# A change to a kernel

A Trainium2 kernel in Tile. Each change is traced through the code before it is run; then its result is given, and at the end why.

## The inputs

From the reference program:

~~~python
kernel_name = 'mk_cond_seq_d4_seqx_r4_95fc21'
~~~

The reference program's inputs, by name, type and shape:

~~~text
x: float32 [8, 512, 256]
itok_B_34_63: int32 [8]
fside_Bx16xSxS_0: float32 [8, 16, 512, 512]
itok_B_0_15: int32 [8]
condB_theta: float32 [8]
condB_phi: float32 [8]
mask_Bx1xSxS_bk0: bool [8, 1, 512, 512]
L0_cond_W_ada: float32 [256, 512]
L0_cond_b_ada: float32 [512]
L0_cond_Wq: float32 [256, 256]
L0_cond_bq: float32 [256]
L0_cond_Wk: float32 [256, 256]
L0_cond_bk: float32 [256]
L0_cond_Wv: float32 [256, 256]
L0_cond_bv: float32 [256]
L0_cond_Wo: float32 [256, 256]
L0_cond_bo: float32 [256]
L0_cond_W1: float32 [256, 1024]
L0_cond_b1: float32 [1024]
L0_cond_W2: float32 [1024, 256]
L0_cond_b2: float32 [256]
L0_cond_g2: float32 [256]
L0_cond_beta2: float32 [256]
L1_cond_down_W: float32 [64, 256]
L1_cond_down_b: float32 [64]
L1_cond_up_W: float32 [256, 64]
L1_cond_up_b: float32 [256]
L1_cond_expert_W: float32 [16, 64, 64]
L1_cond_expert_b: float32 [16, 64]
L1_cond_domain_emb: float32 [16, 64]
L1_cond_ln_gamma: float32 [256]
L1_cond_ln_beta: float32 [256]
L3_cond_down_W: float32 [64, 256]
L3_cond_down_b: float32 [64]
L3_cond_up_W: float32 [256, 64]
L3_cond_up_b: float32 [256]
L3_cond_expert_W: float32 [16, 64, 64]
L3_cond_expert_b: float32 [16, 64]
L3_cond_domain_emb: float32 [16, 64]
L3_cond_ln_gamma: float32 [256]
L3_cond_ln_beta: float32 [256]
~~~

## The kernel

This version passes the check below.

~~~python
from contextlib import ExitStack
import numpy as np
import concourse.bass as bass
import concourse.tile as tile
from concourse import mybir
from concourse.masks import make_identity
from concourse._compat import with_exitstack
F32 = mybir.dt.float32
BF16 = mybir.dt.bfloat16
I32 = mybir.dt.int32
U32 = mybir.dt.uint32
AF = mybir.ActivationFunctionType
ALU = mybir.AluOpType
AX = mybir.AxisListType
P = 128
B, S, D, H, HD, FF = 8, 512, 256, 16, 16, 1024
NT = S // P
NC = D // P
NG = H // 4
NF = FF // P
A, E = 64, 16
A1 = A + 1
AW = A + 2
EPS = 1e-5
MASKED = -1e30
ROUND = 12582912.0
TWO_PI_HI = 6.28125
TWO_PI_LO = 0.0019353071795864769
PI_IN = 3.1415925
C_BQ, C_BK, C_B1, C_G2, C_BETA2, C_DB, C_FREQ, N_COLS = 0, 4, 8, 16, 18, 20, 22, 23
R_ADA, R_BV, R_BO, R_B2, R_UPB, R_GAM, R_BET, N_ROWS = 0, 2, 3, 4, 5, 7, 9, 11
@with_exitstack
def conditioned_sequence_kernel(
    ctx: ExitStack,
    tc: tile.TileContext,
    x: bass.AP,
    bias: bass.AP,
    mask: bass.AP,
    steps: bass.AP,
    domain: bass.AP,
    angles: bass.AP,
    cols_in: bass.AP,
    rows_in: bass.AP,
    w_ada: bass.AP,
    w_q: bass.AP,
    w_k: bass.AP,
    w_v: bass.AP,
    w_o: bass.AP,
    w_1: bass.AP,
    w_2: bass.AP,
    down_w: bass.AP,
    up_w: bass.AP,
    experts: bass.AP,
    out: bass.AP,
):
    nc = tc.nc
    PSUM = bass.MemoryType.PSUM
    const = ctx.enter_context(tc.tile_pool(name="const", bufs=1))
    seq = ctx.enter_context(tc.tile_pool(name="seq", bufs=2))
    att = ctx.enter_context(tc.tile_pool(name="att", bufs=2))
    small = ctx.enter_context(tc.tile_pool(name="small", bufs=4))
    ps_sc = ctx.enter_context(tc.tile_pool(name="ps_sc", bufs=4, space=PSUM))
    ps_pt = ctx.enter_context(tc.tile_pool(name="ps_pt", bufs=2, space=PSUM))
    ps_bg = ctx.enter_context(tc.tile_pool(name="ps_bg", bufs=2, space=PSUM))
    ctx.enter_context(tc.manual_schedule(engines={mybir.EngineType.PE}))
    def load_x(b):
        res = seq.tile([P, NT, D], F32, tag="res", name=f"res_{b}", bufs=3)
        nc.sync.dma_start(res, x[b].rearrange("(t p) d -> p t d", p=P))
        return res
    def load_mask(b):
        m8 = seq.tile([P, NT, S], mybir.dt.uint8, tag="m8", name=f"m8_{b}", bufs=1)
        nc.sync.dma_start(m8, mask[b].rearrange("(t p) k -> p t k", p=P))
        return m8
    def load_bias(u):
        b, g, qt = u
        t = att.tile([P, 4, S], F32, tag="bias", name=f"bias_{b}_{g}_{qt}", bufs=2)
        nc.sync.dma_start(
            t,
            bias[b, 4 * g : 4 * g + 4, qt * P : (qt + 1) * P, :].rearrange("h p k -> p h k"),
        )
        return t
    cols = const.tile([P, N_COLS], F32, tag="cols", name="cols")
    nc.sync.dma_start(cols, cols_in)
    steps_i = const.tile([P, B], I32, tag="steps_i", name="steps_i")
    nc.sync.dma_start(steps_i, steps.partition_broadcast(P))
    ang = const.tile([P, 3 * B], F32, tag="ang", name="ang")
    nc.sync.dma_start(ang[:, B:], angles.partition_broadcast(P))
    dom_i = const.tile([A, B], I32, tag="dom_i", name="dom_i")
    nc.sync.dma_start(dom_i, domain.partition_broadcast(A))
    res_first = load_x(0)
    first = att.tile([P, 3, NC, 2 * D], F32, tag="pT", name="first_weights")
    nc.scalar.dma_start(first[:, 0], w_ada.rearrange("(c p) n -> p c n", p=P))
    nc.scalar.dma_start(first[:, 1], w_q.rearrange("(c p) n -> p c n", p=P))
    nc.scalar.dma_start(first[:, 2], w_k.rearrange("(c p) n -> p c n", p=P))
    b_ada = const.tile([B, 2, D], F32, tag="b_ada", name="b_ada")
    nc.sync.dma_start(
        b_ada.rearrange("p r d -> p (r d)"), rows_in[: 2 * D].partition_broadcast(B)
    )
    bqk2 = const.tile([P, 8], F32, tag="bqk2", name="bqk2")
    nc.gpsimd.memset(bqk2, 0.0)
    for j in range(4):
        nc.sync.dma_start(bqk2[32 * j + HD : 32 * j + 32, :], cols_in[32 * j : 32 * j + HD, 0:8])
    rows3 = const.tile([P, 3, D], F32, tag="rows3", name="rows3")
    nc.sync.dma_start(
        rows3.rearrange("p r d -> p (r d)"),
        rows_in[R_BV * D : (R_B2 + 1) * D].partition_broadcast(P),
    )
    wv = const.tile([P, NC, D], F32, tag="wv", name="wv")
    nc.scalar.dma_start(wv, w_v.rearrange("(c p) n -> p c n", p=P))
    m8_first = load_mask(0)
    wo = const.tile([P, NC, D], F32, tag="wo", name="wo")
    wo_rows = w_o.rearrange("(c m e) n -> m e c n", c=NC, e=32)
    for m in range(8):
        nc.scalar.dma_start(wo[HD * m : HD * (m + 1)], wo_rows[m, :HD])
    w1 = const.tile([P, NC, FF], F32, tag="w1", name="w1")
    nc.scalar.dma_start(w1, w_1.rearrange("(c p) n -> p c n", p=P))
    w2 = const.tile([P, NF, D], F32, tag="w2", name="w2")
    nc.scalar.dma_start(w2, w_2.rearrange("(c p) n -> p c n", p=P))
    rows4 = const.tile([P, 4, D], F32, tag="rows4", name="rows4")
    nc.scalar.dma_start(
        rows4.rearrange("p r d -> p (r d)"),
        rows_in[R_GAM * D : (R_BET + 2) * D].partition_broadcast(P),
    )
    wd = const.tile([P, 2, NC, A], F32, tag="wd", name="wd")
    nc.scalar.dma_start(wd, down_w.rearrange("l (c p) a -> p l c a", p=P))
    wu = const.tile([A1, 2, D], F32, tag="wu", name="wu")
    nc.scalar.dma_start(wu[:A], up_w.rearrange("l a d -> a l d"))
    nc.scalar.dma_start(
        wu[A:A1].rearrange("p l d -> p (l d)"), rows_in[None, R_UPB * D : (R_UPB + 2) * D]
    )
    ident = const.tile([P, P], F32, tag="ident", name="ident")
    make_identity(nc, ident)
    ident16 = const.tile([P, P], BF16, tag="ident16", name="ident16")
    nc.vector.tensor_copy(ident16, ident)
    neg_half = const.tile([P, NT], F32, tag="neg_half", name="neg_half")
    nc.gpsimd.memset(neg_half, -0.5)
    halves = const.tile([P, 2], F32, tag="halves", name="halves")
    id4 = ident.rearrange("p (j u d) -> p u j d", u=2, d=HD)
    for u in range(2):
        nc.vector.tensor_reduce(halves[:, u : u + 1], id4[:, u], AX.XY, ALU.add)
    nc.vector.tensor_scalar(halves, halves, 1.0 / float(np.sqrt(HD)), None, ALU.mult)
    bk = const.tile([P, NC], F32, tag="bk", name="bk")
    nc.vector.tensor_tensor(
        bk,
        cols[:, C_BK : C_BK + NG].rearrange("p (c u) -> p c u", u=2)[:, :, 0],
        bqk2[:, 4:8].rearrange("p (c u) -> p c u", u=2)[:, :, 1],
        ALU.add,
    )
    wq = const.tile([P, NC, NC, P], F32, tag="wq", name="wq")
    wk = const.tile([P, NC, NC, P], F32, tag="wk", name="wk")
    for n, w in ((1, wq), (2, wk)):
        for k in range(NC):
            for c in range(NC):
                src = first[:, n, k, c * 2 * P : (c + 1) * 2 * P]
                src = src.rearrange("p (u j e) -> p u j e", u=2, e=32)[:, :, :, :HD]
                dst = w[:, k, c, :].rearrange("p (j u d) -> p u j d", u=2, d=HD)
                nc.gpsimd.tensor_copy(dst, src)
    v_pads = []
    for i in range(2):
        v_pad = const.tile([P, NT, H, 32], F32, tag=f"v_pad{i}", name=f"v_pad{i}")
        nc.gpsimd.memset(v_pad, 0.0)
        nc.gpsimd.memset(v_pad[:, :, :, HD : HD + 1], 1.0)
        v_pads.append(v_pad)
    hids = []
    for l in range(2):
        hid = const.tile([A1, S], F32, tag=f"hid{l}", name=f"hid{l}")
        nc.gpsimd.memset(hid[A:A1, :], 1.0)
        hids.append(hid)
    BV, BO, B2 = 0, 1, 2
    def row_nt(t, r):
        return t[:, r : r + 1, :].to_broadcast([P, NT, D])
    nc.vector.tensor_scalar(b_ada[:, 0, :], b_ada[:, 0, :], 1.0, None, ALU.add)
    b1s = const.tile([P, NF], F32, tag="b1s", name="b1s")
    nc.vector.tensor_scalar(b1s, cols[:, C_B1 : C_B1 + NF], 0.851, None, ALU.mult)
    stepf = small.tile([P, B], F32, tag="stepf", name="stepf", bufs=1)
    nc.vector.tensor_copy(stepf, steps_i)
    nc.vector.tensor_scalar(
        ang[:, :B], stepf, 40.0, cols[:, C_FREQ : C_FREQ + 1], ALU.mult, ALU.mult
    )
    turns = small.tile([P, 3 * B], F32, tag="turns", name="turns", bufs=1)
    nc.vector.tensor_scalar(turns, ang, float(1.0 / (2.0 * np.pi)), None, ALU.mult)
    nc.vector.tensor_scalar(turns, turns, ROUND, ROUND, ALU.add, ALU.subtract)
    red = small.tile([P, 3 * B], F32, tag="red", name="red", bufs=1)
    nc.vector.scalar_tensor_tensor(red, turns, -TWO_PI_HI, ang, ALU.mult, ALU.add)
    nc.vector.scalar_tensor_tensor(red, turns, -TWO_PI_LO, red, ALU.mult, ALU.add)
    nc.vector.tensor_scalar(red, red, PI_IN, -PI_IN, ALU.min, ALU.max)
    sn = const.tile([P, 3 * B], F32, tag="sn", name="sn")
    nc.scalar.activation(sn, red, AF.Sin)
    cs = const.tile([P, 3 * B], F32, tag="cs", name="cs")
    nc.scalar.activation(cs, red, AF.Sin, scale=0.5)
    nc.vector.tensor_tensor(cs, cs, cs, ALU.mult)
    nc.vector.tensor_scalar(cs, cs, -2.0, 1.0, ALU.mult, ALU.add)
    emb = const.tile([P, NC, B], F32, tag="emb", name="emb")
    for c, t in enumerate((sn, cs)):
        sg = small.tile([P, B], F32, tag="sg", name=f"sg_{c}", bufs=2)
        nc.scalar.activation(sg, t[:, :B], AF.Sigmoid)
        nc.vector.tensor_tensor(emb[:, c, :], sg, t[:, :B], ALU.mult)
    ps = ps_bg.tile([B, 2 * D], F32, tag="bg", name="p_ada")
    for c in range(NC):
        nc.tensor.matmul(
            ps, emb[:, c, :], first[:, 0, c, :], start=(c == 0), stop=(c == NC - 1)
        )
    ada = const.tile([B, 2 * D], F32, tag="ada", name="ada")
    nc.vector.tensor_tensor(ada, ps, b_ada.rearrange("p r d -> p (r d)"), ALU.add)
    ada_rows = tc.dram_tile([B, 2 * D], F32, name="ada_rows")
    nc.sync.dma_start(ada_rows, ada)
    rc = const.tile([P, B, 4], F32, tag="rc", name="rc")
    rs = const.tile([P, B, 4], F32, tag="rs", name="rs")
    for j in range(2):
        a = slice((j + 1) * B, (j + 2) * B)
        for i in range(2):
            nc.vector.tensor_copy(rc[:, :, 2 * j + i], cs[:, a])
        nc.vector.tensor_copy(rs[:, :, 2 * j], sn[:, a])
        nc.vector.tensor_scalar(rs[:, :, 2 * j + 1], sn[:, a], -1.0, None, ALU.mult)
    def layernorm(dst, src, name):
        st = small.tile([P, NT, 6], F32, tag="st", name=f"st_{name}", bufs=2)
        mv = small.tile([P, NT, 2], F32, tag="mv", name=f"mv_{name}", bufs=2)
        for t in range(NT):
            nc.vector.bn_stats(st[:, t, :], src[:, t, :])
            nc.vector.bn_aggr(mv[:, t, :], st[:, t, :])
        rstd = small.tile([P, NT], F32, tag="rstd", name=f"rstd_{name}", bufs=2)
        nc.gpsimd.tensor_scalar(rstd, mv[:, :, 1], EPS, 1.0, ALU.add, ALU.mult)
        nc.gpsimd.tensor_tensor(rstd, rstd, neg_half, ALU.pow)
        for t in range(NT):
            nc.vector.tensor_scalar(
                dst[:, t, :], src[:, t, :], mv[:, t, 0:1], rstd[:, t : t + 1],
                ALU.subtract, ALU.mult,
            )
    def transposed(dst, src, name, scale=None, shift=None):
        for c in range(NC):
            ps = ps_bg.tile([P, S], F32, tag="bg", name=f"pT_{name}_{c}")
            for t in range(NT):
                nc.tensor.transpose(
                    ps[:, t * P : (t + 1) * P], src[:, t, c * P : (c + 1) * P], ident
                )
            if scale is None:
                nc.scalar.copy(dst[:, c, :], ps)
            else:
                nc.vector.tensor_scalar(
                    dst[:, c, :], ps, cols[:, scale + c : scale + c + 1],
                    cols[:, shift + c : shift + c + 1], ALU.mult, ALU.add,
                )
            yield 0.44, (1 if c == NC - 1 else 0)
    def new_xT(name):
        return seq.tile([P, NC, S], F32, tag="xT", name=f"xT_{name}", bufs=2)
    def token_matmuls(name, pairs, width, done):
        for t2 in range(NT // 2):
            ps = ps_bg.tile([P, 2, width], F32, tag="bg", name=f"p_{name}_{t2}")
            cost = 0.0
            for i in range(2):
                terms = pairs(2 * t2 + i)
                for n, (lhsT, rhs) in enumerate(terms):
                    nc.tensor.matmul(
                        ps[:, i, :], lhsT, rhs, start=(n == 0), stop=(n == len(terms) - 1)
                    )
                    cost += 0.43
            done(slice(2 * t2, 2 * t2 + 2), ps)
            yield cost, 0
    state = {}
    def prepare(b, res=None, m8=None):
        res = load_x(b) if res is None else res
        m8 = load_mask(b) if m8 is None else m8
        mod = seq.tile([P, 2, D], F32, tag="mod", name=f"mod_{b}", bufs=1)
        nc.sync.dma_start(
            mod.rearrange("p r d -> p (r d)"), ada_rows[b].partition_broadcast(P)
        )
        neg = seq.tile([P, NT, S], BF16, tag="neg", name=f"neg_{b}")
        nc.vector.tensor_scalar(neg, m8, MASKED, None, ALU.mult)
        yield 0.0, 1
        layernorm(res, res, f"in_{b}")
        yield 0.0, 1
        nc.gpsimd.tensor_tensor(
            res, res, mod[:, 0:1, :].to_broadcast([P, NT, D]), ALU.mult
        )
        nc.gpsimd.tensor_tensor(res, res, mod[:, 1:2, :].to_broadcast([P, NT, D]), ALU.add)
        yield 0.0, 6
        xT = new_xT(f"in_{b}")
        yield from transposed(xT, res, f"in_{b}")
        nc.gpsimd.tensor_tensor(res, res, row_nt(rows3, BO), ALU.add)
        qz = seq.tile([P, 2, NC, S], F32, tag="qz", name=f"qz_{b}")
        kT = seq.tile([P, NC, S], F32, tag="kT", name=f"kT_{b}")
        for c in range(NC):
            ps = ps_bg.tile([P, S], F32, tag="bg", name=f"p_q_{b}_{c}")
            for k in range(NC):
                nc.tensor.matmul(
                    ps, wq[:, k, c, :], xT[:, k, :], start=(k == 0), stop=(k == NC - 1)
                )
            for u in range(2):
                bcol = cols[:, C_BQ + 2 * c : C_BQ + 2 * c + 1] if u == 0 else (
                    bqk2[:, 2 * c + 1 : 2 * c + 2]
                )
                nc.vector.tensor_scalar(
                    qz[:, u, c, :], ps, bcol, halves[:, u : u + 1], ALU.add, ALU.mult
                )
            yield 1.72, 0
            ps = ps_bg.tile([P, S], F32, tag="bg", name=f"p_k_{b}_{c}")
            for k in range(NC):
                nc.tensor.matmul(
                    ps, wk[:, k, c, :], xT[:, k, :], start=(k == 0), stop=(k == NC - 1)
                )
            nc.scalar.activation(kT[:, c, :], ps, AF.Identity, bias=bk[:, c : c + 1])
            yield 1.72, 0
        v_pad = v_pads[b % 2]
        bv = rows3[:, BV, :].rearrange("p (h d) -> p h d", h=H)
        def add_bv(ts, ps):
            for i in range(2):
                nc.vector.tensor_tensor(
                    v_pad[:, ts.start + i, :, :HD],
                    ps[:, i, :].rearrange("p (h d) -> p h d", h=H), bv, ALU.add,
                )
        yield from token_matmuls(
            f"v_{b}",
            lambda t: [(xT[:, c, t * P : (t + 1) * P], wv[:, c, :]) for c in range(NC)],
            D, add_bv,
        )
        state[b] = (res, neg, qz, kT, v_pad)
    def scores(u, bias_t):
        b, g, qt = u
        c, par = divmod(g, 2)
        _, neg, qz, kT, _ = state[b]
        n = f"{b}_{g}_{qt}"
        qs = slice(qt * P, (qt + 1) * P)
        tiles = []
        for j in range(4):
            sc = ps_sc.tile([P, S], F32, tag="sc", name=f"sc_{n}_{j}")
            nc.tensor.matmul(sc, ident16, neg[:, qt, :], start=True, stop=False)
            tiles.append(sc)
        for j in range(4):
            strip = slice(32 * j, 32 * j + 32)
            nc.tensor.matmul(
                tiles[j], qz[strip, par, c, qs], kT[strip, c, :], start=False, stop=True
            )
        low = small.tile([P, 4], F32, tag="low", name=f"low_{n}")
        dif = []
        for j in range(4):
            d = att.tile([P, S], F32, tag="dif", name=f"dif_{n}_{j}", bufs=8)
            nc.vector.tensor_tensor_reduce(
                d, tiles[j], bias_t[:, j, :], -1.0, 3.0e38, ALU.add, ALU.min, low[:, j : j + 1]
            )
            nc.gpsimd.tensor_scalar(d, d, -1.0, low[:, j : j + 1], ALU.mult, ALU.add)
            dif.append(d)
        return dif
    def turned(u, dif, pT, heads):
        b, g, qt = u
        qs = slice((qt % 2) * P, (qt % 2 + 1) * P)
        for j in heads:
            ps = ps_pt.tile([P, NT, P], F32, tag="pt", name=f"pt_{b}_{g}_{qt}_{j}")
            for kc in range(NT):
                nc.tensor.transpose(ps[:, kc, :], dif[j][:, kc * P : (kc + 1) * P], ident)
            nc.scalar.activation(pT[:, :, j, qs], ps, AF.Exp)
    def values(u, pT):
        b, g, qt = u
        half = qt // 2
        v_pad = state[b][4]
        n = f"{b}_{g}_{half}"
        if g == 0 and half == 0:
            live[b] = seq.tile([P, NT, H, HD], F32, tag="ctx", name=f"ctx_{b}", bufs=1)
        pv = ps_bg.tile([P, 2 * P], F32, tag="bg", name=f"pv_{n}")
        for kc in range(NT):
            for j in range(4):
                nc.tensor.matmul(
                    pv[32 * j : 32 * j + 32, :], v_pad[:, kc, 4 * g + j, :], pT[:, kc, j, :],
                    start=(kc == 0), stop=(kc == NT - 1),
                )
        sb = small.tile([P, 2 * P], F32, tag="pvs", name=f"pvs_{n}", bufs=2)
        nc.scalar.copy(sb, pv)
        return sb
    def normalised(u, sb):
        b, g, qt = u
        half = qt // 2
        n = f"{b}_{g}_{half}"
        ps = ps_bg.tile([P, 2, 4, 32], F32, tag="bg", name=f"pc_{n}")
        for i in range(2):
            nc.tensor.transpose(
                ps[:, i].rearrange("p j e -> p (j e)"), sb[:, i * P : (i + 1) * P], ident
            )
        inv = small.tile([P, 2, 4], F32, tag="inv", name=f"inv_{n}", bufs=2)
        nc.vector.reciprocal(inv, ps[:, :, :, HD])
        nc.vector.tensor_tensor(
            live[b][:, 2 * half : 2 * half + 2, 4 * g : 4 * g + 4, :], ps[:, :, :, :HD],
            inv.unsqueeze(3).to_broadcast([P, 2, 4, HD]), ALU.mult,
        )
    live = {}
    def project(b, res):
        c_rows = live.pop(b).rearrange("p t h d -> p t (h d)")
        cT = new_xT(f"ctx_{b}")
        yield from transposed(cT, c_rows, f"ctx_{b}")
        def add(ts, ps):
            nc.vector.tensor_tensor(res[:, ts, :], ps, res[:, ts, :], ALU.add)
        yield from token_matmuls(
            f"o_{b}",
            lambda t: [(cT[:, c, t * P : (t + 1) * P], wo[:, c, :]) for c in range(NC)],
            D, add,
        )
    def feed_forward(b, res):
        hat = seq.tile([P, NT, D], F32, tag="tmp", name=f"hat_{b}", bufs=1)
        layernorm(hat, res, f"ff_{b}")
        nc.gpsimd.tensor_tensor(res, res, row_nt(rows3, B2), ALU.add)
        yield 0.0, 4
        hT = new_xT(f"ff_{b}")
        yield from transposed(hT, hat, f"ff_{b}", C_G2, C_BETA2)
        for half in range(2):
            hs = slice(half * 2 * P, (half + 1) * 2 * P)
            gT = seq.tile([P, NF, 2 * P], F32, tag="gT", name=f"gT_{b}_{half}", bufs=1)
            for f2 in range(NF // 2):
                ps = ps_bg.tile([P, 2, 2 * P], F32, tag="bg", name=f"p_h_{b}_{half}_{f2}")
                sg = seq.tile([P, 2, 2 * P], F32, tag="sig", name=f"sig_{b}_{half}_{f2}", bufs=1)
                for i in range(2):
                    f = 2 * f2 + i
                    for c in range(NC):
                        nc.tensor.matmul(
                            ps[:, i, :], w1[:, c, f * P : (f + 1) * P], hT[:, c, hs],
                            start=(c == 0), stop=(c == NC - 1),
                        )
                for i in range(2):
                    f = 2 * f2 + i
                    nc.scalar.activation(
                        sg[:, i, :], ps[:, i, :], AF.Tanh, bias=b1s[:, f : f + 1], scale=0.851
                    )
                nc.gpsimd.tensor_scalar(sg, sg, 0.5, 0.5, ALU.mult, ALU.add)
                for i in range(2):
                    f = 2 * f2 + i
                    nc.vector.scalar_tensor_tensor(
                        gT[:, f, :], ps[:, i, :], cols[:, C_B1 + f : C_B1 + f + 1], sg[:, i, :],
                        ALU.add, ALU.mult,
                    )
                yield 1.72, 0
            yield 0.0, 1
            ps = ps_bg.tile([P, 2, D], F32, tag="bg", name=f"p_f_{b}_{half}")
            for i in range(2):
                for f in range(NF):
                    nc.tensor.matmul(
                        ps[:, i, :], gT[:, f, i * P : (i + 1) * P], w2[:, f, :],
                        start=(f == 0), stop=(f == NF - 1),
                    )
                    if f % 4 == 3:
                        yield 1.72, 0
            ts = slice(2 * half, 2 * half + 2)
            nc.vector.tensor_tensor(res[:, ts, :], ps, res[:, ts, :], ALU.add)
        yield 0.0, 1
    def adapter(b, l, res):
        xT = new_xT(f"ad{l}_{b}")
        yield from transposed(xT, res, f"ad{l}_{b}")
        ps = ps_bg.tile([A1, D], F32, tag="bg", name=f"p_eu{l}_{b}")
        nc.tensor.matmul(ps, ewT[l][:, b, :], wu[:, l, :], start=True, stop=True)
        eu = seq.tile([A1, D], F32, tag="eu", name=f"eu{l}_{b}", bufs=1)
        nc.vector.tensor_copy(eu, ps)
        ps = ps_bg.tile([A, S], F32, tag="bg", name=f"p_d{l}_{b}")
        for c in range(NC):
            nc.tensor.matmul(ps, wd[:, l, c, :], xT[:, c, :], start=(c == 0), stop=(c == NC - 1))
        hid = hids[l]
        nc.scalar.activation(hid[:A, :], ps, AF.Gelu, bias=cols[:A, C_DB + l : C_DB + l + 1])
        yield 2.15, 2
        def add(ts, ps):
            nc.vector.tensor_tensor(res[:, ts, :], ps, res[:, ts, :], ALU.add)
        yield from token_matmuls(
            f"u{l}_{b}", lambda t: [(hid[:, t * P : (t + 1) * P], eu)], D, add
        )
        layernorm(res, res, f"ad{l}_{b}")
        nc.gpsimd.tensor_tensor(res, res, row_nt(rows4, l), ALU.mult)
        nc.gpsimd.tensor_tensor(res, res, row_nt(rows4, 2 + l), ALU.add)
        yield 0.0, 1
    def rotate(b, res):
        tmp = seq.tile([P, NT, D], F32, tag="tmp", name=f"rot_{b}", bufs=1)
        n4 = NT * D // 4
        xv = res.rearrange("p t (g e) -> p (t g) e", e=4)
        tv = tmp.rearrange("p t (g e) -> p (t g) e", e=4)
        xs = res.rearrange("p t (g u v) -> p (t g) u v", u=2, v=2)
        tsw = tmp.rearrange("p t (g u v) -> p (t g) u v", u=2, v=2)
        rs2 = rs[:, b : b + 1, :].rearrange("p o (u v) -> p o u v", v=2)
        for v in range(2):
            nc.gpsimd.tensor_tensor(
                tsw[:, :, :, v], xs[:, :, :, 1 - v],
                rs2[:, :, :, v].to_broadcast([P, n4, 2]), ALU.mult,
            )
        nc.gpsimd.tensor_tensor(xv, xv, rc[:, b : b + 1, :].to_broadcast([P, n4, 4]), ALU.mult)
        nc.gpsimd.tensor_tensor(xv, xv, tv, ALU.add)
        yield 0.0, 10
    def finish(b):
        res = state[b][0]
        yield from project(b, res)
        yield from feed_forward(b, res)
        yield from adapter(b, 0, res)
        yield from rotate(b, res)
        yield from adapter(b, 1, res)
        nc.gpsimd.dma_start(out[b].rearrange("(t p) d -> p t d", p=P), res)
    ewT = []
    def gather_experts():
        domf = small.tile([A, B], F32, tag="domf", name="domf", bufs=1)
        nc.vector.tensor_copy(domf, dom_i)
        clip = small.tile([A, B], F32, tag="clip", name="clip", bufs=1)
        nc.vector.tensor_scalar(clip, domf, 0.0, float(E - 1), ALU.max, ALU.min)
        valid = const.tile([A, B], F32, tag="valid", name="valid")
        nc.vector.tensor_tensor(valid, domf, clip, ALU.is_equal)
        invalid = const.tile([A, B], F32, tag="invalid", name="invalid")
        nc.vector.tensor_scalar(invalid, valid, -1.0, 1.0, ALU.mult, ALU.add)
        part_i = small.tile([A, 1], I32, tag="part_i", name="part_i", bufs=1)
        nc.gpsimd.iota(part_i, pattern=[[0, 1]], base=0, channel_multiplier=1)
        part = small.tile([A, 1], F32, tag="part", name="part", bufs=1)
        nc.vector.tensor_copy(part, part_i)
        offs = const.tile([A, B], U32, tag="offs", name="offs")
        nc.vector.tensor_scalar(offs, clip, float(A), part, ALU.mult, ALU.add)
        for l in range(2):
            raw = seq.tile([A, B, AW], F32, tag="tmp", name=f"ew{l}", bufs=1)
            for b in range(B):
                nc.gpsimd.indirect_dma_start(
                    out=raw[:, b, :],
                    out_offset=None,
                    in_=experts[l],
                    in_offset=bass.IndirectOffsetOnAxis(ap=offs[:, b : b + 1], axis=0),
                )
            w = raw[:, :, :A]
            nc.vector.tensor_tensor(w, w, valid.unsqueeze(2).to_broadcast([A, B, A]), ALU.mult)
            keep = seq.tile([A, B, A], F32, tag="sig", name=f"keep{l}", bufs=1)
            for b in range(B):
                nc.vector.tensor_scalar(
                    keep[:, b, :], ident[:A, :A], invalid[:, b : b + 1], None, ALU.mult
                )
            nc.vector.tensor_tensor(w, w, keep, ALU.add)
            t = const.tile([A1, B, A1], F32, tag=f"ewT{l}", name=f"ewT{l}")
            nc.gpsimd.memset(t[A:A1], 0.0)
            nc.gpsimd.memset(t[A:A1, :, A:A1], 1.0)
            nc.vector.tensor_tensor(raw[:, :, A], raw[:, :, A], valid, ALU.mult)
            nc.vector.tensor_tensor(t[:A, :, A], raw[:, :, A], raw[:, :, A + 1], ALU.add)
            ps = ps_bg.tile([A, B, A], F32, tag="bg", name=f"p_ew{l}")
            for b in range(B):
                nc.tensor.transpose(ps[:, b, :], raw[:, b, :A], ident[:A, :A])
            nc.vector.tensor_copy(t[:A, :, :A], ps)
            ewT.append(t)
            yield 0.9, 6
    class Others:
        def __init__(self, gens, per_slot):
            self.gens = [[g, 0] for g in gens]
            self.per_slot, self.slot, self.due, self.put = per_slot, 0, 0.0, 0.0
        def fill(self):
            self.slot += 1
            self.due += self.per_slot
            while self.put < self.due:
                for entry in self.gens:
                    if entry[1] <= self.slot:
                        break
                else:
                    return
                got = next(entry[0], None)
                if got is None:
                    self.gens.remove(entry)
                else:
                    self.put += got[0]
                    entry[1] = self.slot + got[1]
        def flush(self):
            while self.gens:
                entry = self.gens[0]
                if next(entry[0], None) is None:
                    self.gens.remove(entry)
    for _ in prepare(0, res_first, m8_first):
        pass
    units = [(b, g, qt) for b in range(B) for g in range(NG) for qt in range(NT)]
    per_batch = NG * NT
    other = Others([prepare(1), gather_experts()], 0.9)
    difs, pTs, sums = {}, {}, {}
    for n in range(len(units) + 4):
        u = units[n] if n < len(units) else None
        if u is not None:
            if n and n % per_batch == 0:
                other.flush()
            difs[n] = scores(u, load_bias(u))
        other.fill()
        if 0 <= n - 1 < len(units):
            b, g, qt = units[n - 1]
            if qt % 2 == 0:
                pTs[(b, g, qt // 2)] = att.tile(
                    [P, NT, 4, 2 * P], F32, tag="pT", name=f"pT_{b}_{g}_{qt // 2}"
                )
            pT = pTs[(b, g, qt // 2)]
            turned(units[n - 1], difs[n - 1], pT, (0, 1))
        other.fill()
        if 0 <= n - 1 < len(units):
            turned(units[n - 1], difs.pop(n - 1), pT, (2, 3))
        other.fill()
        m = n - 2
        if 0 <= m < len(units) and units[m][2] % 2 == 1:
            b, g, qt = units[m]
            sums[m] = values(units[m], pTs.pop((b, g, qt // 2)))
        m = n - 3
        if 0 <= m < len(units) and units[m][2] % 2 == 1:
            normalised(units[m], sums.pop(m))
            if (m + 1) % per_batch == 0:
                b = units[m][0]
                other.flush()
                other = Others([finish(b)] + ([prepare(b + 2)] if b + 2 < B else []), 1.05)
        other.fill()
    other.flush()
def _laid_out(i):
    f = np.float32
    asf = {k: np.asarray(v) for k, v in i.items()}
    def heads_padded(w):
        p = np.zeros((w.shape[0], H, 32), f)
        p[:, :, :HD] = w.reshape(w.shape[0], H, HD)
        return p.reshape(w.shape[0], H * 32)
    def as_cols(v):
        return v.reshape(-1, P).T
    def padded(v):
        p = np.zeros((P, 1), f)
        p[: v.shape[0], 0] = v
        return p
    L0 = {k[8:]: v for k, v in asf.items() if k.startswith("L0_cond_")}
    Ls = [
        {k[8:]: v for k, v in asf.items() if k.startswith(f"L{n}_cond_")} for n in (1, 3)
    ]
    half = D // 2
    freqs = np.exp(np.arange(half, dtype=f) * f(-np.log(10000.0) / (half - 1))).astype(f)
    cols = np.concatenate(
        [
            as_cols(heads_padded(L0["bq"][None])[0]),
            as_cols(heads_padded(L0["bk"][None])[0]),
            as_cols(L0["b1"]),
            as_cols(L0["g2"]),
            as_cols(L0["beta2"]),
            padded(Ls[0]["down_b"]),
            padded(Ls[1]["down_b"]),
            freqs[:, None],
        ],
        axis=1,
    )
    rows = np.concatenate(
        [L0["b_ada"], L0["bv"], L0["bo"], L0["b2"]]
        + [L[k] for k in ("up_b", "ln_gamma", "ln_beta") for L in Ls]
    )
    experts = []
    for L in Ls:
        t = np.concatenate(
            [
                L["expert_W"].transpose(0, 2, 1),
                L["expert_b"][:, :, None],
                L["domain_emb"][:, :, None],
            ],
            axis=2,
        )
        experts.append(t.reshape(E * A, AW))
    return {
        "x": asf["x"],
        "bias": asf["fside_Bx16xSxS_0"],
        "mask": asf["mask_Bx1xSxS_bk0"].reshape(B, S, S),
        "steps": asf["itok_B_34_63"],
        "domain": asf["itok_B_0_15"],
        "angles": np.concatenate([asf["condB_theta"], asf["condB_phi"]]),
        "cols": cols,
        "rows": rows,
        "w_ada": L0["W_ada"],
        "w_q": heads_padded(L0["Wq"]),
        "w_k": heads_padded(L0["Wk"]),
        "w_v": L0["Wv"],
        "w_o": heads_padded(L0["Wo"].T).T,
        "w_1": L0["W1"],
        "w_2": L0["W2"],
        "down_w": np.stack([L["down_W"].T for L in Ls]),
        "up_w": np.stack([L["up_W"].T for L in Ls]),
        "experts0": experts[0],
        "experts1": experts[1],
    }
def kernel(**inputs):
    import concourse.bacc as bacc
    from concourse.bass_utils import run_bass_kernel_spmd
    nc = bacc.Bacc("TRN2", target_bir_lowering=False, num_devices=1)
    arrays, args = {}, {}
    for name, a in _laid_out(inputs).items():
        a = np.ascontiguousarray(a)
        arrays[f"in_{name}"] = a
        args[name] = nc.dram_tensor(
            f"in_{name}", a.shape, mybir.dt.from_np(a.dtype), kind="ExternalInput"
        ).ap()
    out = nc.dram_tensor("out", (B, S, D), F32, kind="ExternalOutput").ap()
    experts = [args.pop("experts0"), args.pop("experts1")]
    with tile.TileContext(nc) as tc:
        conditioned_sequence_kernel(tc, *args.values(), experts, out)
    r = run_bass_kernel_spmd(nc, [arrays], core_ids=[0])
    return r.results[0]["out"]
~~~

## The check

Each version is built for the chip and then run in the instruction-level simulator with its race detector on. The run must end, and the outputs must be finite and agree with the reference within bounds. A version can fail by a data race, a semaphore race, a deadlock, NaN or inf, wrong values, a read of memory that it has not written, or a refusal by the build. The simulator fills memory that was never written with NaN and refuses most reads of bytes that still belong to an earlier tile. Tile gives a tile its slot at its first write; tiles of one tag take their slots in the order in which the code first writes them, while other ready work may be reordered; a deadlock over slots is found when the kernel is built. The race detector takes semaphore waits and drains, with what follows from them, as order. Queue order serves between TensorE's matmuls and transposes, except in the row-tile case below; on another engine it does not order a compute instruction's write after an earlier compute instruction's read, whatever the distance. It also counts as data races, when nothing orders them, two engines on one PSUM bank and 32-partition quadrant, reads included; two matmuls from different row tiles of one tiling mode into one bank and quadrant; and two Pool instructions in which different Q7 cores both read or both write the same 16 partitions, the cores being counted from each operand's start partition. A wait on an engine's compute instruction covers its earlier compute instructions. Most reads of SBUF or PSUM bytes last written under another tensor's name are refused, padding included.

## Change 1, to the kernel above

~~~diff
--- before.py
+++ after.py
@@ -18,6 +18,7 @@
 NC = D // P
 NG = H // 4
 NF = FF // P
+NK = S // 32
 A, E = 64, 16
 A1 = A + 1
 AW = A + 2
@@ -60,8 +61,7 @@
     att = ctx.enter_context(tc.tile_pool(name="att", bufs=2))
     small = ctx.enter_context(tc.tile_pool(name="small", bufs=4))
     ps_sc = ctx.enter_context(tc.tile_pool(name="ps_sc", bufs=4, space=PSUM))
-    ps_pt = ctx.enter_context(tc.tile_pool(name="ps_pt", bufs=2, space=PSUM))
-    ps_bg = ctx.enter_context(tc.tile_pool(name="ps_bg", bufs=2, space=PSUM))
+    ps_bg = ctx.enter_context(tc.tile_pool(name="ps_bg", bufs=4, space=PSUM))
     ctx.enter_context(tc.manual_schedule(engines={mybir.EngineType.PE}))
     def load_x(b):
         res = seq.tile([P, NT, D], F32, tag="res", name=f"res_{b}", bufs=3)
@@ -88,11 +88,11 @@
     dom_i = const.tile([A, B], I32, tag="dom_i", name="dom_i")
     nc.sync.dma_start(dom_i, domain.partition_broadcast(A))
     res_first = load_x(0)
-    first = att.tile([P, 3, NC, 2 * D], F32, tag="pT", name="first_weights")
+    first = att.tile([P, 3, NC, 2 * D], F32, tag="pT", name="first_weights", bufs=3)
     nc.scalar.dma_start(first[:, 0], w_ada.rearrange("(c p) n -> p c n", p=P))
     nc.scalar.dma_start(first[:, 1], w_q.rearrange("(c p) n -> p c n", p=P))
     nc.scalar.dma_start(first[:, 2], w_k.rearrange("(c p) n -> p c n", p=P))
-    b_ada = const.tile([B, 2, D], F32, tag="b_ada", name="b_ada")
+    b_ada = seq.tile([B, 2, D], F32, tag="sig", name="b_ada", bufs=1)
     nc.sync.dma_start(
         b_ada.rearrange("p r d -> p (r d)"), rows_in[: 2 * D].partition_broadcast(B)
     )
@@ -155,17 +155,19 @@
                 src = src.rearrange("p (u j e) -> p u j e", u=2, e=32)[:, :, :, :HD]
                 dst = w[:, k, c, :].rearrange("p (j u d) -> p u j d", u=2, d=HD)
                 nc.gpsimd.tensor_copy(dst, src)
-    v_pads = []
+    v_reps = []
     for i in range(2):
-        v_pad = const.tile([P, NT, H, 32], F32, tag=f"v_pad{i}", name=f"v_pad{i}")
-        nc.gpsimd.memset(v_pad, 0.0)
-        nc.gpsimd.memset(v_pad[:, :, :, HD : HD + 1], 1.0)
-        v_pads.append(v_pad)
-    hids = []
-    for l in range(2):
-        hid = const.tile([A1, S], F32, tag=f"hid{l}", name=f"hid{l}")
-        nc.gpsimd.memset(hid[A:A1, :], 1.0)
-        hids.append(hid)
+        v_rep = const.tile([P, NK, HD + 1, 4], F32, tag=f"v_rep{i}", name=f"v_rep{i}")
+        nc.gpsimd.memset(v_rep[:, :, HD, :], 1.0)
+        v_reps.append(v_rep)
+    hid = const.tile([A1, S], F32, tag="hid", name="hid")
+    nc.gpsimd.memset(hid[A:A1, :], 1.0)
+    bqh = const.tile([P, 2, NC], F32, tag="bqh", name="bqh")
+    for u, src in enumerate((cols[:, C_BQ : C_BQ + NG], bqk2[:, :4])):
+        nc.vector.tensor_scalar(
+            bqh[:, u], src.rearrange("p (c u) -> p c u", u=2)[:, :, u], halves[:, u : u + 1],
+            None, ALU.mult,
+        )
     BV, BO, B2 = 0, 1, 2
     def row_nt(t, r):
         return t[:, r : r + 1, :].to_broadcast([P, NT, D])
@@ -200,7 +202,7 @@
         nc.tensor.matmul(
             ps, emb[:, c, :], first[:, 0, c, :], start=(c == 0), stop=(c == NC - 1)
         )
-    ada = const.tile([B, 2 * D], F32, tag="ada", name="ada")
+    ada = seq.tile([B, 2 * D], F32, tag="vc", name="ada", bufs=1)
     nc.vector.tensor_tensor(ada, ps, b_ada.rearrange("p r d -> p (r d)"), ALU.add)
     ada_rows = tc.dram_tile([B, 2 * D], F32, name="ada_rows")
     nc.sync.dma_start(ada_rows, ada)
@@ -222,7 +224,7 @@
         nc.gpsimd.tensor_scalar(rstd, mv[:, :, 1], EPS, 1.0, ALU.add, ALU.mult)
         nc.gpsimd.tensor_tensor(rstd, rstd, neg_half, ALU.pow)
         for t in range(NT):
-            nc.vector.tensor_scalar(
+            nc.gpsimd.tensor_scalar(
                 dst[:, t, :], src[:, t, :], mv[:, t, 0:1], rstd[:, t : t + 1],
                 ALU.subtract, ALU.mult,
             )
@@ -236,9 +238,9 @@
             if scale is None:
                 nc.scalar.copy(dst[:, c, :], ps)
             else:
-                nc.vector.tensor_scalar(
-                    dst[:, c, :], ps, cols[:, scale + c : scale + c + 1],
-                    cols[:, shift + c : shift + c + 1], ALU.mult, ALU.add,
+                nc.scalar.activation(
+                    dst[:, c, :], ps, AF.Identity, bias=cols[:, shift + c : shift + c + 1],
+                    scale=cols[:, scale + c : scale + c + 1],
                 )
             yield 0.44, (1 if c == NC - 1 else 0)
     def new_xT(name):
@@ -256,7 +258,11 @@
                     cost += 0.43
             done(slice(2 * t2, 2 * t2 + 2), ps)
             yield cost, 0
-    state = {}
+    state, masks, negs = {}, {}, {}
+    def negative(b, qt):
+        t = seq.tile([P, S], BF16, tag=f"neg{qt}", name=f"neg_{b}_{qt}", bufs=1)
+        nc.gpsimd.tensor_scalar(t, masks[b][:, qt, :], MASKED, None, ALU.mult)
+        negs[(b, qt)] = t
     def prepare(b, res=None, m8=None):
         res = load_x(b) if res is None else res
         m8 = load_mask(b) if m8 is None else m8
@@ -264,8 +270,7 @@
         nc.sync.dma_start(
             mod.rearrange("p r d -> p (r d)"), ada_rows[b].partition_broadcast(P)
         )
-        neg = seq.tile([P, NT, S], BF16, tag="neg", name=f"neg_{b}")
-        nc.vector.tensor_scalar(neg, m8, MASKED, None, ALU.mult)
+        masks[b] = m8
         yield 0.0, 1
         layernorm(res, res, f"in_{b}")
         yield 0.0, 1
@@ -286,11 +291,9 @@
                     ps, wq[:, k, c, :], xT[:, k, :], start=(k == 0), stop=(k == NC - 1)
                 )
             for u in range(2):
-                bcol = cols[:, C_BQ + 2 * c : C_BQ + 2 * c + 1] if u == 0 else (
-                    bqk2[:, 2 * c + 1 : 2 * c + 2]
-                )
-                nc.vector.tensor_scalar(
-                    qz[:, u, c, :], ps, bcol, halves[:, u : u + 1], ALU.add, ALU.mult
+                nc.scalar.activation(
+                    qz[:, u, c, :], ps, AF.Identity, bias=bqh[:, u, c : c + 1],
+                    scale=halves[:, u : u + 1],
                 )
             yield 1.72, 0
             ps = ps_bg.tile([P, S], F32, tag="bg", name=f"p_k_{b}_{c}")
@@ -300,30 +303,44 @@
                 )
             nc.scalar.activation(kT[:, c, :], ps, AF.Identity, bias=bk[:, c : c + 1])
             yield 1.72, 0
-        v_pad = v_pads[b % 2]
-        bv = rows3[:, BV, :].rearrange("p (h d) -> p h d", h=H)
+        bv = rows3[:, BV, :].rearrange("p (g j d) -> p g d j", g=NG, j=4)
+        v_rows = tc.dram_tile([S, D], F32, name=f"v_rows_{b}")
         def add_bv(ts, ps):
+            vc = seq.tile([P, 2, NG, HD, 4], F32, tag="vc", name=f"vc_{b}_{ts.start}", bufs=1)
             for i in range(2):
                 nc.vector.tensor_tensor(
-                    v_pad[:, ts.start + i, :, :HD],
-                    ps[:, i, :].rearrange("p (h d) -> p h d", h=H), bv, ALU.add,
+                    vc[:, i], ps[:, i, :].rearrange("p (g j d) -> p g d j", g=NG, j=4), bv,
+                    ALU.add,
                 )
+            nc.sync.dma_start(
+                v_rows.rearrange("(t p) f -> p t f", p=P)[:, ts, :],
+                vc.rearrange("p t g d j -> p t (g d j)"),
+            )
         yield from token_matmuls(
             f"v_{b}",
             lambda t: [(xT[:, c, t * P : (t + 1) * P], wv[:, c, :]) for c in range(NC)],
             D, add_bv,
         )
-        state[b] = (res, neg, qz, kT, v_pad)
+        state[b] = (res, v_rows, qz, kT)
+    def load_values(b, g):
+        v_rep = v_reps[(b * NG + g) % 2]
+        src = state[b][1].rearrange("(m k) (g f) -> k m g f", k=32, g=NG)
+        for a in range(4):
+            nc.sync.dma_start(
+                v_rep[32 * a : 32 * a + 32, :, :HD, :].rearrange("p m d j -> p m (d j)"),
+                src[:, :, g, :],
+            )
+        return v_rep
     def scores(u, bias_t):
         b, g, qt = u
         c, par = divmod(g, 2)
-        _, neg, qz, kT, _ = state[b]
+        _, _, qz, kT = state[b]
         n = f"{b}_{g}_{qt}"
         qs = slice(qt * P, (qt + 1) * P)
         tiles = []
         for j in range(4):
             sc = ps_sc.tile([P, S], F32, tag="sc", name=f"sc_{n}_{j}")
-            nc.tensor.matmul(sc, ident16, neg[:, qt, :], start=True, stop=False)
+            nc.tensor.matmul(sc, ident16, negs[(b, qt)], start=True, stop=False)
             tiles.append(sc)
         for j in range(4):
             strip = slice(32 * j, 32 * j + 32)
@@ -331,54 +348,55 @@
                 tiles[j], qz[strip, par, c, qs], kT[strip, c, :], start=False, stop=True
             )
         low = small.tile([P, 4], F32, tag="low", name=f"low_{n}")
-        dif = []
+        d = att.tile([P, 4, S], F32, tag="dif", name=f"dif_{n}")
         for j in range(4):
-            d = att.tile([P, S], F32, tag="dif", name=f"dif_{n}_{j}", bufs=8)
             nc.vector.tensor_tensor_reduce(
-                d, tiles[j], bias_t[:, j, :], -1.0, 3.0e38, ALU.add, ALU.min, low[:, j : j + 1]
-            )
-            nc.gpsimd.tensor_scalar(d, d, -1.0, low[:, j : j + 1], ALU.mult, ALU.add)
-            dif.append(d)
-        return dif
-    def turned(u, dif, pT, heads):
-        b, g, qt = u
-        qs = slice((qt % 2) * P, (qt % 2 + 1) * P)
-        for j in heads:
-            ps = ps_pt.tile([P, NT, P], F32, tag="pt", name=f"pt_{b}_{g}_{qt}_{j}")
-            for kc in range(NT):
-                nc.tensor.transpose(ps[:, kc, :], dif[j][:, kc * P : (kc + 1) * P], ident)
-            nc.scalar.activation(pT[:, :, j, qs], ps, AF.Exp)
-    def values(u, pT):
-        b, g, qt = u
-        half = qt // 2
-        v_pad = state[b][4]
-        n = f"{b}_{g}_{half}"
-        if g == 0 and half == 0:
+                d[:, j, :], tiles[j], bias_t[:, j, :], -1.0, 3.0e38, ALU.add, ALU.min,
+                low[:, j : j + 1],
+            )
+            nc.scalar.activation(
+                d[:, j, :], d[:, j, :], AF.Exp, bias=low[:, j : j + 1], scale=-1.0
+            )
+        return d
+    def turned(u, d, pT):
+        qt = u[2]
+        for half in range(2):
+            ks = slice(half * S // 2, (half + 1) * S // 2)
+            nc.vector.transpose(
+                pT[half][:, :, :, qt, :].rearrange("p j m q -> p (j m) q"), d[:, :, ks]
+            )
+    def values(b, g, pT, v_rep):
+        n = f"{b}_{g}"
+        if g == 0:
             live[b] = seq.tile([P, NT, H, HD], F32, tag="ctx", name=f"ctx_{b}", bufs=1)
-        pv = ps_bg.tile([P, 2 * P], F32, tag="bg", name=f"pv_{n}")
-        for kc in range(NT):
-            for j in range(4):
-                nc.tensor.matmul(
-                    pv[32 * j : 32 * j + 32, :], v_pad[:, kc, 4 * g + j, :], pT[:, kc, j, :],
-                    start=(kc == 0), stop=(kc == NT - 1),
-                )
-        sb = small.tile([P, 2 * P], F32, tag="pvs", name=f"pvs_{n}", bufs=2)
-        nc.scalar.copy(sb, pv)
+        pvs = [ps_bg.tile([P, NT, 32], F32, tag="bg", name=f"pv_{n}_{a}") for a in range(4)]
+        for m in range(NK):
+            half, mm = divmod(m, NK // 2)
+            for a in range(4):
+                strip = slice(32 * a, 32 * a + 32)
+                for j in range(4):
+                    nc.tensor.matmul(
+                        pvs[a][32 * j : 32 * j + HD + 1].rearrange("p t q -> p (t q)"),
+                        v_rep[strip, m, :, j],
+                        pT[half][strip, j, mm].rearrange("p t q -> p (t q)"),
+                        start=(m == 0), stop=(m == NK - 1),
+                    )
+        sb = small.tile([P, NT, 4, 32], F32, tag="pvs", name=f"pvs_{n}", bufs=1)
+        for a in range(4):
+            nc.scalar.copy(sb[:, :, a, :], pvs[a])
         return sb
-    def normalised(u, sb):
-        b, g, qt = u
-        half = qt // 2
-        n = f"{b}_{g}_{half}"
-        ps = ps_bg.tile([P, 2, 4, 32], F32, tag="bg", name=f"pc_{n}")
-        for i in range(2):
+    def normalised(b, g, sb):
+        ps = ps_bg.tile([P, NT, 4, 32], F32, tag="bg", name=f"pc_{b}_{g}")
+        for t in range(NT):
             nc.tensor.transpose(
-                ps[:, i].rearrange("p j e -> p (j e)"), sb[:, i * P : (i + 1) * P], ident
-            )
-        inv = small.tile([P, 2, 4], F32, tag="inv", name=f"inv_{n}", bufs=2)
+                ps[:, t].rearrange("p j e -> p (j e)"),
+                sb[:, t].rearrange("p a q -> p (a q)"), ident,
+            )
+        inv = small.tile([P, NT, 4], F32, tag="inv", name=f"inv_{b}_{g}", bufs=2)
         nc.vector.reciprocal(inv, ps[:, :, :, HD])
         nc.vector.tensor_tensor(
-            live[b][:, 2 * half : 2 * half + 2, 4 * g : 4 * g + 4, :], ps[:, :, :, :HD],
-            inv.unsqueeze(3).to_broadcast([P, 2, 4, HD]), ALU.mult,
+            live[b][:, :, 4 * g : 4 * g + 4, :], ps[:, :, :, :HD],
+            inv.unsqueeze(3).to_broadcast([P, NT, 4, HD]), ALU.mult,
         )
     live = {}
     def project(b, res):
@@ -444,11 +462,10 @@
         ps = ps_bg.tile([A1, D], F32, tag="bg", name=f"p_eu{l}_{b}")
         nc.tensor.matmul(ps, ewT[l][:, b, :], wu[:, l, :], start=True, stop=True)
         eu = seq.tile([A1, D], F32, tag="eu", name=f"eu{l}_{b}", bufs=1)
-        nc.vector.tensor_copy(eu, ps)
+        nc.scalar.copy(eu, ps)
         ps = ps_bg.tile([A, S], F32, tag="bg", name=f"p_d{l}_{b}")
         for c in range(NC):
             nc.tensor.matmul(ps, wd[:, l, c, :], xT[:, c, :], start=(c == 0), stop=(c == NC - 1))
-        hid = hids[l]
         nc.scalar.activation(hid[:A, :], ps, AF.Gelu, bias=cols[:A, C_DB + l : C_DB + l + 1])
         yield 2.15, 2
         def add(ts, ps):
@@ -554,40 +571,46 @@
                     self.gens.remove(entry)
     for _ in prepare(0, res_first, m8_first):
         pass
+    for qt in range(NT):
+        negative(0, qt)
     units = [(b, g, qt) for b in range(B) for g in range(NG) for qt in range(NT)]
     per_batch = NG * NT
-    other = Others([prepare(1), gather_experts()], 0.9)
-    difs, pTs, sums = {}, {}, {}
-    for n in range(len(units) + 4):
+    other = Others([prepare(1), gather_experts()], 1.2)
+    difs, pTs, v_groups, sums = {}, {}, {}, {}
+    for n in range(len(units) + 5):
         u = units[n] if n < len(units) else None
         if u is not None:
+            b, g, qt = u
             if n and n % per_batch == 0:
                 other.flush()
             difs[n] = scores(u, load_bias(u))
+            if qt == 0:
+                v_groups[(b, g)] = load_values(b, g)
+            if g == NG - 1 and b + 1 < B:
+                negative(b + 1, qt)
         other.fill()
         if 0 <= n - 1 < len(units):
             b, g, qt = units[n - 1]
-            if qt % 2 == 0:
-                pTs[(b, g, qt // 2)] = att.tile(
-                    [P, NT, 4, 2 * P], F32, tag="pT", name=f"pT_{b}_{g}_{qt // 2}"
-                )
-            pT = pTs[(b, g, qt // 2)]
-            turned(units[n - 1], difs[n - 1], pT, (0, 1))
+            if qt == 0:
+                pTs[(b, g)] = [
+                    att.tile(
+                        [P, 4, NK // 2, NT, 32], F32, tag="pT", name=f"pT_{b}_{g}_{h}", bufs=3
+                    )
+                    for h in range(2)
+                ]
+            turned(units[n - 1], difs.pop(n - 1), pTs[(b, g)])
+        m = n - 2
+        if 0 <= m < len(units) and units[m][2] == NT - 1:
+            b, g, _ = units[m]
+            sums[m] = values(b, g, pTs.pop((b, g)), v_groups.pop((b, g)))
         other.fill()
-        if 0 <= n - 1 < len(units):
-            turned(units[n - 1], difs.pop(n - 1), pT, (2, 3))
-        other.fill()
-        m = n - 2
-        if 0 <= m < len(units) and units[m][2] % 2 == 1:
-            b, g, qt = units[m]
-            sums[m] = values(units[m], pTs.pop((b, g, qt // 2)))
         m = n - 3
-        if 0 <= m < len(units) and units[m][2] % 2 == 1:
-            normalised(units[m], sums.pop(m))
+        if 0 <= m < len(units) and units[m][2] == NT - 1:
+            b, g, _ = units[m]
+            normalised(b, g, sums.pop(m))
             if (m + 1) % per_batch == 0:
-                b = units[m][0]
                 other.flush()
-                other = Others([finish(b)] + ([prepare(b + 2)] if b + 2 < B else []), 1.05)
+                other = Others([finish(b)] + ([prepare(b + 2)] if b + 2 < B else []), 1.4)
         other.fill()
     other.flush()
 def _laid_out(i):
~~~

### Trace

1. Hunks in order.
- `NK` = 16.
- `ps_pt` removed; `ps_bg` grows to 4 slots. PSUM holds 4 + 4 banks.
- `first` gets `pT` bufs=3; `b_ada` moves to tag `sig`.
- `v_pads` become two `v_rep` [128,16,17,4]; one `hid`; new `bqh`.
- `ada` moves to tag `vc`.
- The layernorm scaling moves to GpSimd; the scaled evacuation in `transposed` moves to ScalarE.
- `negative` makes tags `neg0..3`, bufs=1; `prepare` stores `masks[b]`.
- `qz` is written by ScalarE.
- V goes through `vc` and DRAM `v_rows`; `load_values` fills `v_rep`.
- `scores`: one `dif` tile [128,4,512], Exp in place.
- `turned`: VectorE transpose into two `pT` tiles per group.
- `values`: four `bg` tiles at once; `sb` bufs=1. `normalised` covers four tiles.
- `eu` is copied by ScalarE; shared `hid`.
- Main loop: three fills per trip, rates 1.2 and 1.4.

2. SBUF bytes per partition, small tiles rounded up to 32.
- const: weights and rows 30720, identities 768, `wq`/`wk` 4096, `v_rep` 8704, `hid` 2048, `ewT` 4160, small tiles 1056: 51552.
- seq: res 12288, m8 2048, mod 2048, neg 4096, xT 8192, qz 16384, kT 8192, ctx 4096, tmp 4096, gT 8192, sig 2048, eu 1024, vc 2048: 74752.
- att: bias 16384, pT 49152, dif 16384: 81920.
- small: 2048 + 992 = 3040.
The total is 211264. The Trainium skill's "SBUF — State Buffer" gives about 208 KiB usable, 212992 bytes. It fits by about 1,600.

3. Operand legality. The GpSimd additions touch `src`, `dst`, `mv`, `rstd`, `masks[b]`, `t`, `v_rep` and `hid`, all in SBUF. The ScalarE additions read one PSUM tile with [128,1] SBUF bias and scale. `nc.vector.transpose` has a [128,32,32] output view and a [128,4,256] input view, 1024 elements each. The builder's shape check is not printed, so nothing rests on it.

4. Shared tags. `b_ada` is last read when `ada` is formed, before `keep0` takes `sig`. `ada` is last read by the DMA to `ada_rows`, before `vc_0_0` is written. `negative(b + 1, qt)` follows `scores`, the last reader of `negs[(b, qt)]` at g=3. `m8_{b+1}` is read during batch b, and `prepare(b + 2)` loads the next mask during batch b+1. None of these closes a cycle.

5. `pT` slots. At n=5, `turned` writes `pT_0_1_0` into the third slot, and `pT_0_1_1` needs the slot of `pT_0_0_0`. That slot is freed by the m=0..7 matmuls of `values(0, 0)` in the same trip. Those need only group-0 transposes and `v_rep0`, both written earlier. The wait can end, provided `values` gets its PSUM tiles.

6. `bg` demand of `values`. `pvs = [ps_bg.tile(...) for a in range(4)]`. The loop is `for m`, then `for a`, so m=0 first-writes all four tiles. Each is freed only by `nc.scalar.copy(sb[:, :, a, :], pvs[a])`, after m=15. All four slots are needed together. Can another `bg` tile be unfinished at that point? In `feed_forward`, `p_f_{b}_{half}` takes 16 matmuls with `if f % 4 == 3: yield 1.72, 0` inside. It is freed only by the add into `res` after the last one. `tc.manual_schedule(engines={mybir.EngineType.PE})` is read as holding TensorE to the written order. The Trainium skill's "TensorE: Matmul & The Clock Gate" states that matmuls start and end in program order.

7. Slot numbering. `Others([finish(0), prepare(2)], 1.4)` is made at n=18 (m=15), before the third fill, which is slot 1. Then n=19 has slots 2–4, n=20 has 5–7, n=21 has 8–10, n=22 has 11–13, n=23 has 14–16, n=24 has 17–19, n=25 has 20–22. `values` runs when `units[n-2]` has qt=3, after the first fill: after slot 8 (n=21) and after slot 20 (n=25).

8. Running `fill`, with F = finish, Q = prepare, due = 1.4 × slot.
- Slot 1 (1.4): F transposes, put 0.88, ready at 2. Q loads, ready at 2.
- Slot 2 (2.8): F two `p_o`, put 4.32. Slot 3 (4.2): nothing.
- Slot 4: F layernorm, ready at 8. Q layernorm. Slot 5: Q, ready at 11.
- Slot 8 (11.2): F transposes, put 5.20, ready at 9. `values` at n=21 meets no open tile.
- Slot 9 (12.6): four `p_h`, put 12.08, then `yield 0.0, 1`.
- Slot 10 (14.0): `p_f_0_0` twice, 15.52. Slot 12: 17.24. Slot 13: 18.96.
- Slot 14 (19.6): add, `p_h` f2=0, 20.68. Slot 15: 22.40.
- Slot 16 ties at 22.4. Whichever way rounding falls, f2=2 is done by slot 17 (24.12) and f2=3 at slot 18 (25.84).
- Slot 19 (26.6): F `yield 0.0, 1`, ready at 20. Q transposes, put 26.72.
- Slot 20 (28.0): F is first in the list. `p_f_0_1` is first-written with i=0, f=0..3; put 28.44, and the fill stops.
`values(1, 1)` follows (m=23, unit b=1, g=1, qt=3) with `p_f_0_1` at 4 of 16 matmuls.

9. The cycle. `p_f_0_1` holds one slot. `pv_1_1_0`, `_1` and `_2` take the other three once earlier tiles drain. The first matmul into `pv_1_1_3` needs a fifth. `p_f_0_1` is freed by an add that needs 12 matmuls written after `values`. The three `pv` tiles are freed by copies that need matmuls m=1..15, written after the stalled one. TensorE cannot reach any of them. This deadlock over slots follows from Python counters alone.

10. PSUM banks in `values`. Row tile a writes only `pvs[a]`, 512 bytes padded to a bank. The four j groups start at partitions 0, 32, 64 and 96. The Trainium skill's "PSUM — Partial Sum Buffer" states that groups in different quadrants of a bank are independent. No collision arises.

11. Partitions read. The matmuls write `32 * j : 32 * j + HD + 1`, 17 of each 32 partitions. The old `v_pad` had 32 columns and wrote all of them. `nc.scalar.copy(sb[:, :, a, :], pvs[a])` reads all 128 partitions, and columns 0..127 of those banks last belonged to earlier `bg` tiles. The simulator would refuse this read at n=5.

12. Values. The 32×32 block transpose puts key k of block m on partition 32a+k, for queries 32a+q. `load_values` copies the same keys to all four strips, in `d j` order matching `vc`. `(ps + b) × halves` equals `ps × halves + bqh`. `exp(low − d)` is unchanged. The ones column sits at index 16, where `ps[:, :, :, HD]` reads it. The arithmetic agrees.

13. Weighing. Two faults are certain: the slot cycle of step 9 and the stale read of step 11. The read needs the simulator to run, while a slot deadlock is found at the build, so the deadlock should be met first. The remaining doubts are the unprinted transpose check and the thin space margin. The forecast is a deadlock on tag `bg` at `values(1, 1)`.

Verdict before the run: it deadlocks (chance of passing: 2 in 100).

### Result

The version deadlocked.

~~~text
DeadlockException: Deadlock detected!
Tile res_3_4018 (needed by I-4019, InstDMACopy from kernel.py::68) is waiting for a slot of tag 'res' of pool 'seq' (bufs=3); all of that tag's slots are held by res_0_83, res_1_312, res_2_2114.
Tile m8_3_4020 (needed by I-4021, InstDMACopy from kernel.py::72) is waiting for a slot of tag 'm8' of pool 'seq' (bufs=1); all of that tag's slots are held by m8_2_2116.
Tile neg_2_0_3176 (needed by I-3177, InstTensorScalarPtr from kernel.py::264) is waiting for a slot of tag 'neg0' of pool 'seq' (bufs=1); all of that tag's slots are held by neg_1_0_1381.
Tile neg_2_1_3217 (needed by I-3218, InstTensorScalarPtr from kernel.py::264) is waiting for a slot of tag 'neg1' of pool 'seq' (bufs=1); all of that tag's slots are held by neg_1_1_1409.
Tile neg_2_2_3559 (needed by I-3560, InstTensorScalarPtr from kernel.py::264) is waiting for a slot of tag 'neg2' of pool 'seq' (bufs=1); all of that tag's slots are held by neg_1_2_1704.
Tile neg_2_3_3595 (needed by I-3596, InstTensorScalarPtr from kernel.py::264) is waiting for a slot of tag 'neg3' of pool 'seq' (bufs=1); all of that tag's slots are held by neg_1_3_1740.
Tile mod_4_5926 (needed by I-5927, InstDMACopy from kernel.py::270) is waiting for a slot of tag 'mod' of pool 'seq' (bufs=1); all of that tag's slots are held by mod_3_4022.
Tile pT_1_2_1_2774 (needed by I-2776, InstStreamTranspose from kernel.py::365) is waiting for a slot of tag 'pT' of pool 'att' (bufs=3); all of that tag's slots are held by pT_1_1_0_2263, pT_1_1_1_2264, pT_1_2_0_2773.
Tile pv_1_1_3_2780 (needed by I-2793, InstMatmult from kernel.py::378) is waiting for a slot of tag 'bg' of pool 'ps_bg' (bufs=4); all of that tag's slots are held by p_f_0_1_2768, pv_1_1_0_2777, pv_1_1_1_2778, pv_1_1_2_2779.
Tile bias_1_3_0_3148 (needed by I-3149, InstDMACopy from kernel.py::77) is waiting for a slot of tag 'bias' of pool 'att' (bufs=2); all of that tag's slots are held by bias_1_2_2_3050, bias_1_2_3_3097.
[cut]
~~~

## Trying a fix

Step 9 found it: `pv_1_1_3` waits while `p_f_0_1`, `pv_1_1_0`, `pv_1_1_1` and `pv_1_1_2` hold all four `bg` slots; the other printed waits follow. The repair must close `p_f` before yielding. For step 11's stale read the patch takes 32-column outputs, and SBUF has to hold the wider `v_rep`.

~~~diff
--- before.py
+++ after.py
@@ -158,5 +158,6 @@
     v_reps = []
     for i in range(2):
-        v_rep = const.tile([P, NK, HD + 1, 4], F32, tag=f"v_rep{i}", name=f"v_rep{i}")
+        v_rep = const.tile([P, NK + 1, HD + 1, 4], F32, tag=f"v_rep{i}", name=f"v_rep{i}")
+        nc.gpsimd.memset(v_rep[:, NK, :HD, :], 0.0)
         nc.gpsimd.memset(v_rep[:, :, HD, :], 1.0)
         v_reps.append(v_rep)
@@ -328,5 +329,5 @@
         for a in range(4):
             nc.sync.dma_start(
-                v_rep[32 * a : 32 * a + 32, :, :HD, :].rearrange("p m d j -> p m (d j)"),
+                v_rep[32 * a : 32 * a + 32, :NK, :HD, :].rearrange("p m d j -> p m (d j)"),
                 src[:, :, g, :],
             )
@@ -377,6 +378,8 @@
                 for j in range(4):
                     nc.tensor.matmul(
-                        pvs[a][32 * j : 32 * j + HD + 1].rearrange("p t q -> p (t q)"),
-                        v_rep[strip, m, :, j],
+                        pvs[a][32 * j : 32 * j + 32].rearrange("p t q -> p (t q)"),
+                        v_rep.rearrange("p m e j -> p (m e) j")[
+                            strip, (HD + 1) * m : (HD + 1) * m + 32, j
+                        ],
                         pT[half][strip, j, mm].rearrange("p t q -> p (t q)"),
                         start=(m == 0), stop=(m == NK - 1),
@@ -452,8 +455,7 @@
                         start=(f == 0), stop=(f == NF - 1),
                     )
-                    if f % 4 == 3:
-                        yield 1.72, 0
             ts = slice(2 * half, 2 * half + 2)
             nc.vector.tensor_tensor(res[:, ts, :], ps, res[:, ts, :], ALU.add)
+            yield 6.88, 0
         yield 0.0, 1
     def adapter(b, l, res):
~~~

Every generator now yields with its `bg` tile evacuated, so `values` can gather four slots. Its 32-column stationary runs 15 rows into the next key block, giving finite rows that `normalised` ignores; the last block runs into a zeroed one. That costs 576 bytes with rounding: 211840 of about 212,800. The remaining risks are the thin space margin and faults that the simulator has not yet reached, such as in the 32-row matmul tiles. Chance of passing: 69 in 100.

The patched version passed the check.

The pass confirms that step 9's cycle is gone and that the wider `v_rep` builds within SBUF; the patched version was not run on a chip. The 32-column hunks were not tested alone, so step 11's read is not proven a fault. The patch cures the cycle. It gives up the interleaving of other work inside a half's 16 `p_f` matmuls. Taking the `pvs` tiles two at a time in `values` would leave a slot for the open `p_f` tile, so the "must" before the patch is too strong; that repair was not run.

## Why change 1 failed

With TensorE held to the written order, a stage that holds every slot of a tag until its last matmul gets its last slot only when no earlier tile that holds one needs, for its release, a matmul written after the stage's. The slot rule comes from the message and the check's statement, the order from the code. Before the change, the same yield inside `p_f` was harmless: `values` took one `pv` tile of 2 slots, beside one open tile.

On a chip. The build stops while the instructions are being ordered, so no program exists and nothing reaches a chip.

The trace in hindsight. Steps 6 to 9 decided it; the count from 26.72 to 28.44 at slot 20 recomputes. Step 6 rested on a reading of `manual_schedule`, which the deadlock bears out. Step 3 is too wide on ScalarE: the added Exp reads `d` in SBUF with the scale -1.0, and the copies into `eu` and `sb` are given no bias or scale; the forecast does not rest on it. Step 13's doubts about the transpose check and the space are eased: the patched version built and ran with the same transpose and with more SBUF in use. Step 13 calls two faults certain, but no run showed the second: the failing version stopped at the build, and the patched version has `values` write all 32 partitions of each quadrant, so the read of step 11 is neither confirmed nor refuted.

To carry over. When a change makes one stage hold every slot of a PSUM tag at once under a written TensorE order, list the interleaved generators that yield between the first and the last matmul into a tile of that tag, and run the fill counters to see whether such a tile is open when the stage starts.
